# A change to a kernel

A Trainium2 kernel in raw Bass. Each change is traced through the code before it is run; then its result is given, and at the end why.

## The inputs

From the reference program:

~~~python
kernel_name = 'mk_perceiver_d1_seqx_r8_4dff60'
~~~

The reference program's inputs, by name, type and shape:

~~~text
x: float32 [64, 64, 128]
ctx_1024: float32 [64, 128, 128]
L0_xattn_Wq: float32 [128, 128]
L0_xattn_bq: float32 [128]
L0_xattn_Wk: float32 [128, 128]
L0_xattn_bk: float32 [128]
L0_xattn_Wv: float32 [128, 128]
L0_xattn_bv: float32 [128]
L0_xattn_Wo: float32 [128, 128]
L0_xattn_bo: float32 [128]
L0_xattn_gamma: float32 [128]
L0_xattn_beta: float32 [128]
L0_attn_Wq: float32 [128, 128]
L0_attn_bq: float32 [128]
L0_attn_Wk: float32 [128, 128]
L0_attn_bk: float32 [128]
L0_attn_Wv: float32 [128, 128]
L0_attn_bv: float32 [128]
L0_attn_Wo: float32 [128, 128]
L0_attn_bo: float32 [128]
L0_ffn_shared_w1: float32 [512, 128]
L0_ffn_shared_w2: float32 [128, 512]
L0_ffn_experts_w1: float32 [8, 512, 128]
L0_ffn_experts_w2: float32 [8, 128, 512]
L0_ffn_gate_w: float32 [8, 128]
~~~

## The kernel

This version passes the check below. Parts that the changes do not touch are left out, as marked.

~~~python
import numpy as np
import concourse.bass as bass
from concourse import mybir
from contextlib import ExitStack
F32 = mybir.dt.float32
F16 = mybir.dt.float16
BF16 = mybir.dt.bfloat16
U32 = mybir.dt.uint32
ALU = mybir.AluOpType
ACT = mybir.ActivationFunctionType
AX = mybir.AxisListType
B, S, SK, D = 64, 64, 128, 128
HEADS = 16
HD = D // HEADS
P = 128
EPS = 1e-5
E, HID = 8, 512
XSCALE = float(HD) ** -0.5
ASCALE = float(D) ** -0.5
MASKED = -1e30
CONSTS = 23
NT = B * S // P
HALVES = 16
PAIRS = 2
CB = 4
GROUPS = 4
JH = 4
UNITS = PAIRS * GROUPS
VW = 2 * HD + 1
NE = E + 1
CH = HID // P
GT = 4
FG = NT // GT
NK = NE * CH
RING = 4
ROWS = ["xbq", "xbk", "xbv", "xbo", "abq", "abk", "abv", "abo", "gamma", "beta"]
MATS = ["xWq", "xWk", "xWv", "xWo", "aWq", "aWk", "aWv", "aWo"]
MISC = [("xnT", 0, 1, 0), ("qk", 0, -2, 1),
# ... lines 39 to 44 left out
LAG = 2
ON_POOL = (1, 4, 6)
WSCALE = 256.0
SLOT_OF = {n: s for n, s, _, _ in MISC}
def valid(h):
    return not isinstance(h, int) or 0 <= h < HALVES
def need(eng, sem, value):
    if not isinstance(value, int) or value > 0:
        eng.wait_ge(sem, value)
def perceiver(nc, x, ctx, mats, rows, sw1, sw2, ew1, ew2, gate_w, out):
    es = ExitStack()
    with es:
        def sb(name, shape, dt=F32):
            return es.enter_context(nc.sbuf_tensor(name, shape, dt))
        def sem(name):
            return es.enter_context(nc.semaphore(name))
        attention = ExitStack()
        def asb(name, shape, dt=F32):
            return attention.enter_context(nc.sbuf_tensor(name, shape, dt))
        x_all = sb("x_all", [P, NT, D])
        x2T_hi = sb("x2T_hi", [P, NT * P], F16)
        x2T_lo = sb("x2T_lo", [P, NT * P], F16)
        ident = sb("ident", [P, P])
# ... lines 68 to 72 left out
        minus_half = sb("minus_half", [P, 2])
        eps2 = sb("eps2", [P, 2])
        scratch = sb("scratch", [P, 8])
# ... lines 76 to 83 left out
        iota8 = sb("iota8", [P, E])
        mat_in = asb("mat_in", [P, len(MATS), D])
        WT = asb("WT", [P, len(MATS), D])
        ctx_in = asb("ctx_in", [P, 2, CB, D])
        mv = asb("mv", [P, 4, 2, 2])
        st = asb("st", [P, 4, 2, 6])
        rstd = asb("rstd", [P, 4, 2])
# ... lines 91 to 109 left out
        OT = asb("OT", [P, 2 * P])
# ... lines 111 to 118 left out
        QT = asb("QT", [P, 2 * P])
        KT = asb("KT", [P, 2 * P])
# ... lines 121 to 128 left out
        AT = asb("AT", [P, 2 * P])
# ... lines 130 to 132 left out
        W1_hi = sb("W1_hi", [P, NE, HID], F16)
        W1_lo = sb("W1_lo", [P, NE, HID], F16)
        W2_hi = sb("W2_hi", [P, NE, CH, D], F16)
        W2_lo = sb("W2_lo", [P, NE, CH, D], F16)
# ... lines 137 to 140 left out
        g12 = sb("g12", [P, NT, 2])
        gtmp = sb("gtmp", [P, NT])
        oneh = sb("oneh", [P, NT, E])
        gates = sb("gates", [P, NT, E])
        h32 = [sb(f"h32_{r}", [P, GT * P]) for r in range(RING)]
        h_hi = [sb(f"h_hi{r}", [P, GT * P], F16) for r in range(RING)]
        h_lo = [sb(f"h_lo{r}", [P, GT * P], F16) for r in range(RING)]
        bank = [es.enter_context(nc.psum_tensor(f"bank{n}", [P, 512], F32)) for n in range(8)]
# ... lines 149 to 151 left out
        X_ps = bank[6:8]
        XB = {n: X_ps[b] for n, _, _, b in MISC}
        U_ps = bank[0:4]
        Y_ps = bank[4:7]
# ... lines 156 to 158 left out
        consts, consts_pool = sem("consts"), sem("consts_pool")
# ... lines 160 to 168 left out
        LN = ["x", "y", "x1", "x2"]
# ... lines 170 to 177 left out
        wt_pe, wt_hi, wt_lo = sem("wt_pe"), sem("wt_hi"), sem("wt_lo")
        lg_pe, lg_ev, gate_step, gate_exp = sem("lg_pe"), sem("lg_ev"), sem("gate_step"), sem("gate_exp")
        u_done, silu_done, hhi_done, hlo_done = sem("u_done"), sem("silu_done"), sem("hhi_done"), sem("hlo_done")
        d_done, acc_done = sem("d_done"), sem("acc_done")
# ... lines 182 to 186 left out
        def two_tiles(h):
            return slice(2 * h, 2 * h + 2) if isinstance(h, int) else bass.ds(h * 2, 2)
        def one_tile(h, t):
            return slice(2 * h + t, 2 * h + t + 1) if isinstance(h, int) else bass.ds(h * 2 + t, 1)
        def half_cols(h):
            return slice(2 * P * h, 2 * P * (h + 1)) if isinstance(h, int) else bass.ds(h * (2 * P), 2 * P)
        def all_steps(eng, step):
            for h in range(-2, 2):
                step(h, h % 2)
            with eng.Fori(1, (HALVES - 2) // 2) as i:
                step(i * 2, 0)
                step(i * 2 + 1, 1)
            for h in range(HALVES - 2, HALVES + 2):
                step(h, h % 2)
        def low_of(h, s):
            if s in ON_POOL:
                return p_lo_pool, h * len(ON_POOL) + ON_POOL.index(s) + 1
            others = [n for n in range(UNITS) if n not in ON_POOL]
            return p_lo_dve, h * len(others) + others.index(s) + 1
# ... lines 206 to 219 left out
        @block.sync
        def _(sp):
            for n, m in enumerate(mats):
                sp.dma_start(mat_in[:, n, :], m).then_inc(mats_in, 16)
            def load(h, r):
                tiles = two_tiles(h)
                batches = slice(CB * h, CB * h + CB) if isinstance(h, int) else bass.ds(h * CB, CB)
                need(sp, x_in, 16 * h)
                sp.dma_start(x_all[:, tiles, :], x_v[:, tiles, :]).then_inc(x_in, 16)
                need(sp, mm["ctxT"], h - 1)
                need(sp, ctx_loaded, 16 * h)
                sp.dma_start(ctx_in[:, r, :, :],
                             ctx_v[:, batches, :]).then_inc(ctx_loaded, 16)
            load(0, 0)
            load(1, 1)
            with sp.Fori(1, HALVES // 2) as i:
                load(i * 2, 0)
                load(i * 2 + 1, 1)
            for e in range(NE):
                w1 = ew1[e] if e < E else sw1
                w2 = ew2[e] if e < E else sw2
                if e > 0:
                    sp.wait_ge(wt_pe, 2 * e - 1)
                sp.dma_start(w_in[:, 0, :, :], w1.rearrange("(c p) d -> p c d", p=P)).then_inc(w_loaded[0], 16)
                if e > 0:
                    sp.wait_ge(wt_pe, 2 * e)
                sp.dma_start(w_in[:, 1, :, :], w2.rearrange("d (c h) -> d c h", h=P)).then_inc(w_loaded[1], 16)
            with sp.Fori(0, FG) as i:
                tiles = bass.ds(i * GT, GT)
                sp.wait_ge(acc_done, (i + 1) * (1 + GT * E))
                sp.dma_start(out_v[:, tiles, :], x_all[:, tiles, :]).then_inc(stored, 16)
            sp.wait_ge(stored, 16 * FG)
        @block.gpsimd
        def _(pool):
# ... lines 254 to 279 left out
            def root(n, h):
                i = LN.index(n)
                pool.wait_ge(stat[n], h * 4 + 4)
                need(pool, normed[n], h * 2)
                pool.tensor_tensor(vpe[:, i, :], mv[:, i, :, 1], eps2[:, :], ALU.add).then_inc(vpe_done[n], 1)
                pool.wait_ge(vpe_done[n], h + 1)
                pool.tensor_tensor(rstd[:, i, :], vpe[:, i, :], minus_half[:, :], ALU.pow).then_inc(rstd_done[n], 1)
# ... lines 287 to 329 left out
        @block.scalar
        def _(act):
# ... lines 332 to 343 left out
            def col(name):
                n = ROWS.index(name)
                return vec[:, n:n + 1]
            def evacuate(name, h, dst, src, func=ACT.Copy, **kw):
                act.wait_ge(mm[name], h + 1)
                act.activation(dst, src, func, **kw).then_inc(ev[name], 1)
# ... lines 350 to 416 left out
            act.wait_ge(gate_step, 1)
            act.activation(gtmp[:, :], g12[:, :, 0], ACT.Exp).then_inc(gate_exp, 1)
            for n in range(2 * NE):
                act.wait_ge(wt_pe, n + 1)
                dst = (W1_hi[:, n // 2, :], W2_hi[:, n // 2, :, :])[n % 2]
                act.activation(dst, X_ps[n % 2][:, :], ACT.Copy, scale=WSCALE).then_inc(wt_hi, 1)
            def split(i, k):
                n = i * NK + k
                act.wait_ge(silu_done, n + 1)
                need(act, d_done, n - RING + 1)
                act.activation(h_hi[k % RING][:, :], h32[k % RING][:, :], ACT.Copy).then_inc(hhi_done, 1)
            def feed(i, last=False):
                for k in range(NK):
                    n = i * NK + k
                    act.wait_ge(u_done, n + 1)
                    need(act, hlo_done, n - RING + 1)
                    act.activation(h32[k % RING][:, :], U_ps[k % 4][:, :], ACT.Silu, scale=1.0 / WSCALE).then_inc(silu_done, 1)
                    split(i, k)
            feed(0)
            with act.Fori(1, FG) as i:
                feed(i)
        @block.vector
        def _(dve):
# ... lines 440 to 461 left out
            def normalise(n, h, src, dst):
                i = LN.index(n)
                dve.wait_ge(rstd_done[n], h + 1)
                dve.wait_ge(stat[n], h * 4 + 4)
                for t in range(2):
                    dve.tensor_scalar(dst[:, t, :], src[:, t, :], mv[:, i, t, 0:1], rstd[:, i, t:t + 1],
                                      ALU.subtract, ALU.mult).then_inc(normed[n], 1)
# ... lines 469 to 482 left out
            def step(h, r):
                a, b, c = h + 1, h - 1, h - 2
                for s in range(UNITS):
# ... lines 486 to 551 left out
                        statistics("x2", c, x_all[:, two_tiles(c), :])
# ... lines 553 to 563 left out
                        normalise("x2", c, x_all[:, two_tiles(c), :], x2n)
                    if s == 7 and valid(c):
# ... lines 566 to 588 left out
            for n in range(2):
                dst = (gates, oneh)[n]
                dve.tensor_tensor(dst[:, :, :], iota8[:, :].unsqueeze(1).broadcast_to([P, NT, E]),
                                  idxf[:, :, n].unsqueeze(2).broadcast_to([P, NT, E]), ALU.is_equal).then_inc(gate_step, 1)
            dve.wait_ge(gate_step, 7)
            for n in range(2):
                dst = (gates, oneh)[n]
                dve.tensor_tensor(dst[:, :, :], dst[:, :, :],
                                  g12[:, :, n].unsqueeze(2).broadcast_to([P, NT, E]), ALU.mult).then_inc(gate_step, 1)
            dve.wait_ge(gate_step, 9)
            dve.tensor_tensor(gates[:, :, :], gates[:, :, :], oneh[:, :, :], ALU.add).then_inc(gate_step, 1)
            dve.wait_ge(gate_step, 10)
            dve.tensor_scalar(gates[:, :, :], gates[:, :, :], 1.0 / WSCALE, None, ALU.mult).then_inc(gate_step, 1)
            for n in range(2 * NE):
                dve.wait_ge(wt_hi, n + 1)
                lo = (W1_lo[:, n // 2, :], W2_lo[:, n // 2, :, :])[n % 2]
                hi = (W1_hi[:, n // 2, :], W2_hi[:, n // 2, :, :])[n % 2]
                src = X_ps[0][:, :] if n % 2 == 0 else X_ps[1][:, :].rearrange("p (c d) -> p c d", d=D)
                dve.scalar_tensor_tensor(lo, src, WSCALE, hi, ALU.mult, ALU.subtract).then_inc(wt_lo, 1)
            dve.wait_ge(gate_step, 11)
            def add_up(i, e):
                dve.wait_ge(d_done, i * NK + CH * (e + 1))
                base = i * (1 + GT * E)
                if e == 0:
                    tiles = x_all[:, bass.ds(i * GT, GT) if not isinstance(i, int) else slice(i * GT, (i + 1) * GT), :]
                    dve.scalar_tensor_tensor(tiles, Y_ps[0][:, :].rearrange("p (t d) -> p t d", d=D), 1.0 / WSCALE, tiles,
                                             ALU.mult, ALU.add).then_inc(acc_done, 1)
                    return
                dve.wait_ge(acc_done, base + 1 + GT * (e - 1))
                for t in range(GT):
                    tile = x_all[:, at(i * GT + t), :].rearrange("p t d -> p (t d)")
                    gate = gates[:, at(i * GT + t), e - 1]
                    last = dve.scalar_tensor_tensor(tile, Y_ps[e % 3][:, t * D:t * D + D], gate, tile,
                                                    ALU.mult, ALU.add)
                    last.then_inc(acc_done, 1)
            def at(n):
                return slice(n, n + 1) if isinstance(n, int) else bass.ds(n, 1)
            def feed(i):
                for k in range(NK):
                    n = i * NK + k
                    dve.wait_ge(hhi_done, n + 1)
                    need(dve, d_done, n - RING + 1)
                    dve.tensor_tensor(h_lo[k % RING][:, :], h32[k % RING][:, :], h_hi[k % RING][:, :],
                                      ALU.subtract).then_inc(hlo_done, 1)
                    if k % CH == 1 and k > CH:
                        add_up(i, k // CH - 1)
                add_up(i, NE - 1)
            feed(0)
            with dve.Fori(1, FG) as i:
                feed(i)
        @block.tensor
        def _(pe):
# ... lines 641 to 662 left out
            def W(name):
                return WT[:, MATS.index(name), :]
# ... lines 665 to 797 left out
            for n in range(2 * NE):
# ... lines 799 to 805 left out
            pe.wait_ge(wt_lo, 2 * NE)
            def cols(i):
                return slice(GT * P * i, GT * P * (i + 1)) if isinstance(i, int) else bass.ds(i * (GT * P), GT * P)
            def expert(n):
                return E if n == 0 else n - 1
            def up(i, k):
                n = i * NK + k
                e, c = expert(k // CH), k % CH
                need(pe, silu_done, n - 3)
                for m, (w, xx) in enumerate(((W1_hi, x2T_hi), (W1_hi, x2T_lo), (W1_lo, x2T_hi))):
                    last = pe.matmul(U_ps[k % 4][:, :], w[:, e, c * P:c * P + P], xx[:, cols(i)],
                                     start=(m == 0), stop=(m == 2))
                last.then_inc(u_done, 1)
            def down(i, k):
                n = i * NK + k
                ei, c = k // CH, k % CH
                e = expert(ei)
                if c == 0:
                    if ei < 3:
                        need(pe, acc_done, (i - 1) * (1 + GT * E) + 1 + GT * (ei + 6))
                    else:
                        pe.wait_ge(acc_done, i * (1 + GT * E) + 1 + GT * (ei - 3))
                pe.wait_ge(hhi_done, n + 1)
                pe.wait_ge(hlo_done, n + 1)
                for t in range(GT):
                    for m, (hh, w) in enumerate(((h_hi, W2_hi), (h_hi, W2_lo), (h_lo, W2_hi))):
                        last = pe.matmul(Y_ps[ei % 3][:, t * D:t * D + D], hh[k % RING][:, t * P:t * P + P], w[:, e, c, :],
                                         start=(c == 0 and t == 0 and m == 0),
                                         stop=(c == CH - 1 and t == GT - 1 and m == 2))
                last.then_inc(d_done, 1)
            AHEAD = 2
            def feed(i, more):
                for k in range(NK):
                    if k + AHEAD < NK:
                        up(i, k + AHEAD)
                    elif more:
                        up(i + 1, k + AHEAD - NK)
                    down(i, k)
            for k in range(AHEAD):
                up(0, k)
            feed(0, True)
            with pe.Fori(1, FG - 1) as i:
                feed(i, True)
            feed(FG - 1, False)
    return nc
_NAMES = {"xWq": "L0_xattn_Wq", "xWk": "L0_xattn_Wk", "xWv": "L0_xattn_Wv", "xWo": "L0_xattn_Wo",
# ... lines 852 to 855 left out
def kernel(**inputs):
# ... lines 857 to 860 left out
    for name, a in inputs.items():
        a = np.ascontiguousarray(a)
        arrays["in_" + name] = a
        aps[name] = nc.dram_tensor("in_" + name, a.shape, mybir.dt.from_np(a.dtype), kind="ExternalInput").ap()
    out = nc.dram_tensor("out_0", (B, S, D), F32, kind="ExternalOutput").ap()
# ... lines 866 to 871 left out
~~~

## The check

Each version is built for the chip and then run in the instruction-level simulator with its race detector on. The run must end, and the outputs must be finite and agree with the reference within bounds. A version can fail by a data race, a semaphore race, a deadlock, NaN or inf, wrong values, a read of memory that it has not written, or a refusal by the build. The simulator fills memory that was never written with NaN and refuses most reads of bytes that still belong to an earlier tile. The race detector takes semaphore waits and drains, with what follows from them, as order. Queue order serves between TensorE's matmuls and transposes, except in the row-tile case below; on another engine it does not order a compute instruction's write after an earlier compute instruction's read, whatever the distance. It also counts as data races, when nothing orders them, two engines on one PSUM bank and 32-partition quadrant, reads included; two matmuls from different row tiles of one tiling mode into one bank and quadrant; and two Pool instructions in which different Q7 cores both read or both write the same 16 partitions, the cores being counted from each operand's start partition. A wait on an engine's compute instruction covers its earlier compute instructions. Most reads of SBUF or PSUM bytes last written under another tensor's name are refused, padding included.

## Change 1, to the kernel above

~~~diff
--- before.py
+++ after.py
@@ -6,6 +6,7 @@
 F16 = mybir.dt.float16
 BF16 = mybir.dt.bfloat16
 U32 = mybir.dt.uint32
+I32 = mybir.dt.int32
 ALU = mybir.AluOpType
 ACT = mybir.ActivationFunctionType
 AX = mybir.AxisListType
@@ -18,7 +19,7 @@
 XSCALE = float(HD) ** -0.5
 ASCALE = float(D) ** -0.5
 MASKED = -1e30
-CONSTS = 23
+CONSTS = 57
 NT = B * S // P
 HALVES = 16
 PAIRS = 2
@@ -29,10 +30,23 @@
 VW = 2 * HD + 1
 NE = E + 1
 CH = HID // P
+RING = 4
 GT = 4
 FG = NT // GT
-NK = NE * CH
-RING = 4
+BEFORE = FG // 2
+BT = 2
+BR = BT * P
+U_N = GT * P
+BU = CH // 2
+T = B * S
+REGION = T + BR
+ROW = D + 2
+BLOCKS = -(-((2 * T + E * (BR - 1)) // BR) // 8) * 8
+LB = 8
+N0 = BEFORE * CH
+N1 = N0 + BLOCKS * BU
+NU = N1 + (FG - BEFORE) * CH
+NOWHERE = 1 << 20
 ROWS = ["xbq", "xbk", "xbv", "xbo", "abq", "abk", "abv", "abo", "gamma", "beta"]
 MATS = ["xWq", "xWk", "xWv", "xWo", "aWq", "aWk", "aWv", "aWo"]
 MISC = [("xnT", 0, 1, 0), ("qk", 0, -2, 1),
@@ -64,6 +78,7 @@
         x_all = sb("x_all", [P, NT, D])
         x2T_hi = sb("x2T_hi", [P, NT * P], F16)
         x2T_lo = sb("x2T_lo", [P, NT * P], F16)
+        rows_of = sb("rows_of", [P, NT, 2, ROW])
         ident = sb("ident", [P, P])
         neg_ident = sb("neg_ident", [P, P], BF16)
         ones_row = sb("ones_row", [1, P])
@@ -82,6 +97,15 @@
         gate_hi = sb("gate_hi", [P, E], F16)
         gate_lo = sb("gate_lo", [P, E], F16)
         iota8 = sb("iota8", [P, E])
+        before = sb("before", [P, P], F16)
+        ones16 = sb("ones16", [P, P], F16)
+        region = sb("region", [P, E])
+        block_no = sb("block_no", [1, BLOCKS + 1])
+        block_no_i = sb("block_no_i", [1, BLOCKS + 1], I32)
+        fills = sb("fills", [1, T // BR])
+        fills_i = sb("fills_i", [1, T // BR], I32)
+        upto = sb("upto", [1, E, E])
+        padding = sb("padding", [P, BT, ROW])
         mat_in = asb("mat_in", [P, len(MATS), D])
         WT = asb("WT", [P, len(MATS), D])
         ctx_in = asb("ctx_in", [P, 2, CB, D])
@@ -130,21 +154,46 @@
         x2n = asb("x2n", [P, 2, D])
         attention.close()
         w_in = sb("w_in", [P, 2, CH, P])
-        W1_hi = sb("W1_hi", [P, NE, HID], F16)
-        W1_lo = sb("W1_lo", [P, NE, HID], F16)
-        W2_hi = sb("W2_hi", [P, NE, CH, D], F16)
-        W2_lo = sb("W2_lo", [P, NE, CH, D], F16)
+        W1_hi = sb("W1_hi", [P, NE * HID], F16)
+        W1_lo = sb("W1_lo", [P, NE * HID], F16)
+        W2_hi = sb("W2_hi", [P, NE * HID], F16)
+        W2_lo = sb("W2_lo", [P, NE * HID], F16)
         lg = sb("lg", [P, NT, E])
         top = sb("top", [P, NT, 8])
         idx = sb("idx", [P, NT, 8], U32)
         idxf = sb("idxf", [P, NT, 2])
         g12 = sb("g12", [P, NT, 2])
         gtmp = sb("gtmp", [P, NT])
-        oneh = sb("oneh", [P, NT, E])
-        gates = sb("gates", [P, NT, E])
-        h32 = [sb(f"h32_{r}", [P, GT * P]) for r in range(RING)]
-        h_hi = [sb(f"h_hi{r}", [P, GT * P], F16) for r in range(RING)]
-        h_lo = [sb(f"h_lo{r}", [P, GT * P], F16) for r in range(RING)]
+        chosen = [sb(f"chosen{n}", [P, NT, E], F16) for n in range(2)]
+        either = sb("either", [P, NT, E], F16)
+        row_at = sb("row_at", [P, NT, E])
+        row_pick = sb("row_pick", [P, NT, E])
+        row_f = sb("row_f", [P, NT, 2])
+        row_no = sb("row_no", [P, 2, NT], U32)
+        per_tile = sb("per_tile", [P, E], F16)
+        load = sb("load", [1, E])
+        fill = sb("fill", [1, E, T // BR])
+        nblocks = sb("nblocks", [1, E])
+        last_block = sb("last_block", [1, E])
+        t88 = sb("t88", [1, E, E])
+        passed = sb("passed", [1, BLOCKS + 1, E])
+        t408 = sb("t408", [1, BLOCKS + 1, E])
+        b_exp = sb("b_exp", [1, BLOCKS + 1])
+        b_row = sb("b_row", [1, BLOCKS + 1])
+        b_first = sb("b_first", [1, BLOCKS + 1])
+        w_col = sb("w_col", [1, BLOCKS + 1], I32)
+        row0 = sb("row0", [1, BLOCKS + 1], I32)
+        pad0 = sb("pad0", [1, E], I32)
+        h32 = [sb(f"h32_{r}", [P, U_N]) for r in range(RING)]
+        h_hi = [sb(f"h_hi{r}", [P, U_N], F16) for r in range(RING)]
+        h_lo = [sb(f"h_lo{r}", [P, U_N], F16) for r in range(RING)]
+        xrow = [sb(f"xrow{r}", [P, BT, ROW]) for r in range(LB)]
+        xT_hi = [sb(f"xT_hi{r}", [P, BR], F16) for r in range(2)]
+        xT_lo = [sb(f"xT_lo{r}", [P, BR], F16) for r in range(2)]
+        y_sb = [sb(f"y_sb{r}", [P, BT, D]) for r in range(RING)]
+        yt = [sb(f"yt{r}", [P, 2, GT, D]) for r in range(2)]
+        listed = nc.dram_tensor("listed", (E * REGION + BR, ROW), F32).ap()
+        results = nc.dram_tensor("results", (2 * T, D), F32).ap()
         bank = [es.enter_context(nc.psum_tensor(f"bank{n}", [P, 512], F32)) for n in range(8)]
         T_ps = bank[0:2]
         M_ps = bank[2:4]
@@ -152,7 +201,8 @@
         X_ps = bank[6:8]
         XB = {n: X_ps[b] for n, _, _, b in MISC}
         U_ps = bank[0:4]
-        Y_ps = bank[4:7]
+        Y_ps = bank[4:6]
+        R_ps = bank[0]
         mats_in, rows_in, x_in, ctx_loaded = sem("mats_in"), sem("rows_in"), sem("x_in"), sem("ctx_loaded")
         w_loaded = [sem(f"w_loaded{r}") for r in range(2)]
         gate_loaded, gate_split = sem("gate_loaded"), sem("gate_split")
@@ -178,7 +228,16 @@
         wt_pe, wt_hi, wt_lo = sem("wt_pe"), sem("wt_hi"), sem("wt_lo")
         lg_pe, lg_ev, gate_step, gate_exp = sem("lg_pe"), sem("lg_ev"), sem("gate_step"), sem("gate_exp")
         u_done, silu_done, hhi_done, hlo_done = sem("u_done"), sem("silu_done"), sem("hhi_done"), sem("hlo_done")
-        d_done, acc_done = sem("d_done"), sem("acc_done")
+        d_done, y_done = sem("d_done"), sem("y_done")
+        picked, ranked, placed, padded = sem("picked"), sem("ranked"), sem("placed"), sem("padded")
+        table, tables_ready = sem("table"), sem("tables_ready")
+        row_step, rows_full = sem("row_step"), sem("rows_full")
+        listed_done = sem("listed_done")
+        loaded = [sem(f"loaded{r}") for r in range(LB)]
+        xT_pe, xT_hi_done, xT_lo_done = sem("xT_pe"), sem("xT_hi_done"), sem("xT_lo_done")
+        scattered = [sem(f"scattered{r}") for r in range(RING)]
+        yt_loaded = [sem(f"yt_loaded{r}") for r in range(2)]
+        yt_summed, routed_added = sem("yt_summed"), sem("routed_added")
         stored = sem("stored")
         block = es.enter_context(nc.Block())
         x_v = x.rearrange("(t two) s d -> (two s) t d", two=2)
@@ -217,6 +276,8 @@
                 if b == own and valid(hh):
                     eng.wait_ge(ev[n], (hh + 1) * (2 if n == "z" else 1))
                     return
+        def one(n):
+            return slice(n, n + 1) if isinstance(n, int) else bass.ds(n, 1)
         @block.sync
         def _(sp):
             for n, m in enumerate(mats):
@@ -244,9 +305,38 @@
                 if e > 0:
                     sp.wait_ge(wt_pe, 2 * e)
                 sp.dma_start(w_in[:, 1, :, :], w2.rearrange("d (c h) -> d c h", h=P)).then_inc(w_loaded[1], 16)
-            with sp.Fori(0, FG) as i:
-                tiles = bass.ds(i * GT, GT)
-                sp.wait_ge(acc_done, (i + 1) * (1 + GT * E))
+            sp.wait_ge(consts_pool, CONSTS)
+            sp.dma_start(listed[E * REGION:E * REGION + BR, :].rearrange("(a p) d -> p a d", p=P),
+                         padding[:, :, :]).then_inc(padded, 16)
+            sp.wait_ge(tables_ready, 3)
+            for e in range(E):
+                first = sp.value_load(pad0[0:1, e:e + 1], min_val=0, max_val=E * REGION - BR)
+                sp.dma_start(listed[bass.ds(first, BR), :].rearrange("(a p) d -> p a d", p=P),
+                             padding[:, :, :]).then_inc(padded, 16)
+            sp.wait_ge(padded, 16 * (E + 1))
+            sp.wait_ge(listed_done, 16 * 2 * NT)
+            def fetch(i):
+                for b in range(LB):
+                    need(sp, scattered[b % RING], i * (32 * LB // RING) + 32 * (b // RING - 1))
+                    first = sp.value_load(row0[0:1, one(i * LB + b)], min_val=0, max_val=E * REGION)
+                    sp.dma_start(xrow[b][:, :, :], listed[bass.ds(first, BR), :].rearrange("(a p) d -> p a d", p=P)
+                                 ).then_inc(loaded[b], 16)
+            fetch(0)
+            with sp.Fori(1, BLOCKS // LB) as i:
+                fetch(i)
+            for r in range(RING):
+                sp.wait_ge(scattered[r], 32 * (BLOCKS // RING))
+            res = results.rearrange("(n t p) d -> p n t d", p=P, n=2)
+            for g in range(FG):
+                if g >= 2:
+                    sp.wait_ge(routed_added, g - 1)
+                for n in range(2):
+                    sp.dma_start(yt[g % 2][:, n, :, :], res[:, n, g * GT:g * GT + GT, :]).then_inc(yt_loaded[g % 2], 16)
+            for g in range(FG):
+                tiles = slice(g * GT, g * GT + GT)
+                sp.wait_ge(routed_added, g + 1)
+                if g >= BEFORE:
+                    sp.wait_ge(y_done, BEFORE + BLOCKS + g - BEFORE + 1)
                 sp.dma_start(out_v[:, tiles, :], x_all[:, tiles, :]).then_inc(stored, 16)
             sp.wait_ge(stored, 16 * FG)
         @block.gpsimd
@@ -277,10 +367,30 @@
                 pool.memset(V_lo[r][:, :, 2 * HD:VW], 0.0).then_inc(consts_pool, 1)
             for e in range(E):
                 pool.memset(iota8[:, e:e + 1], float(e)).then_inc(consts_pool, 1)
+                pool.memset(region[:, e:e + 1], float(e * REGION)).then_inc(consts_pool, 1)
+                pool.memset(upto[:, e, 0:e + 1], 1.0).then_inc(consts_pool, 1)
+                if e < E - 1:
+                    pool.memset(upto[:, e, e + 1:E], 0.0).then_inc(consts_pool, 1)
+            pool.memset(ones16[:, :], 1.0).then_inc(consts_pool, 1)
+            pool.memset(padding[:, :, :], 0.0).then_inc(consts_pool, 1)
+            pool.memset(before[:, :], 1.0).then_inc(consts_pool, 1)
+            pool.iota(block_no_i[:, :], pattern=[[1, BLOCKS + 1]], base=0, channel_multiplier=0).then_inc(consts_pool, 1)
+            pool.iota(fills_i[:, :], pattern=[[BR, T // BR]], base=0, channel_multiplier=0).then_inc(consts_pool, 1)
+            for n in range(2):
+                pool.iota(rows_of[:, :, n, D:D + 1].bitcast(I32), pattern=[[P, NT], [0, 1]], base=n * T,
+                          channel_multiplier=1).then_inc(consts_pool, 1)
+            pool.wait_ge(consts_pool, CONSTS - 4)
+            pool.affine_select(out=before[:, :], in_=before[:, :], compare_op=ALU.is_gt, fill=0.0, base=0,
+                               pattern=[[1, P]], channel_multiplier=-1).then_inc(consts_pool, 1)
+            pool.memset(padding[:, :, D:D + 1].bitcast(I32), NOWHERE).then_inc(consts_pool, 1)
+            pool.tensor_copy(block_no[:, :], block_no_i[:, :]).then_inc(consts_pool, 1)
+            pool.tensor_copy(fills[:, :], fills_i[:, :]).then_inc(consts_pool, 1)
             def root(n, h):
                 i = LN.index(n)
                 pool.wait_ge(stat[n], h * 4 + 4)
                 need(pool, normed[n], h * 2)
+                if n == "x2":
+                    need(pool, rows_full, h * 2)
                 pool.tensor_tensor(vpe[:, i, :], mv[:, i, :, 1], eps2[:, :], ALU.add).then_inc(vpe_done[n], 1)
                 pool.wait_ge(vpe_done[n], h + 1)
                 pool.tensor_tensor(rstd[:, i, :], vpe[:, i, :], minus_half[:, :], ALU.pow).then_inc(rstd_done[n], 1)
@@ -327,6 +437,27 @@
                                            bcast[:, 3:4, :].broadcast_to([P, 2, D]), ALU.add).then_inc(xb_done, 1)
             pool.wait_ge(setup_dve, 3)
             all_steps(pool, step)
+            for n in range(2):
+                pool.wait_ge(placed, 2 + n)
+                for t in range(NT):
+                    pool.indirect_dma_start(out=listed[:, :], out_offset=bass.IndirectOffsetOnAxis(ap=row_no[:, n, t:t + 1], axis=0),
+                                            in_=rows_of[:, t, n, :], in_offset=None).then_inc(listed_done, 16)
+            def scatter(i):
+                for b in range(LB):
+                    pool.wait_ge(y_done, i * LB + BEFORE + b + 1)
+                    pool.tensor_tensor(scratch[:, 4:5], minus_half[:, 0:1], minus_half[:, 0:1], ALU.add)
+                    for t in range(BT):
+                        pool.indirect_dma_start(out=results[:, :],
+                                                out_offset=bass.IndirectOffsetOnAxis(ap=xrow[b][:, t, D:D + 1].bitcast(U32), axis=0),
+                                                in_=y_sb[b % RING][:, t, :], in_offset=None,
+                                                bounds_check=2 * T - 1, oob_is_err=False).then_inc(scattered[b % RING], 16)
+            scatter(0)
+            with pool.Fori(1, BLOCKS // LB) as i:
+                scatter(i)
+            for g in range(FG):
+                pool.wait_ge(yt_loaded[g % 2], 32 * (g // 2 + 1))
+                pool.tensor_tensor(yt[g % 2][:, 0, :, :], yt[g % 2][:, 0, :, :], yt[g % 2][:, 1, :, :],
+                                   ALU.add).then_inc(yt_summed, 1)
         @block.scalar
         def _(act):
             for n, v in enumerate(rows):
@@ -414,27 +545,44 @@
                         need(act, v_done, u - 3)
                         act.activation(p_hi[:, s % 4, :], p32[:, s % 2, :], ACT.Copy).then_inc(p_hi_done, 1)
             all_steps(act, step)
+            def weights_hi(n):
+                act.wait_ge(wt_pe, n + 1)
+                dst = (W1_hi, W2_hi)[n % 2]
+                act.activation(dst[:, n // 2 * HID:n // 2 * HID + HID], X_ps[n % 2][:, :], ACT.Copy, scale=WSCALE).then_inc(wt_hi, 1)
+            weights_hi(0)
+            weights_hi(1)
             act.wait_ge(gate_step, 1)
             act.activation(gtmp[:, :], g12[:, :, 0], ACT.Exp).then_inc(gate_exp, 1)
-            for n in range(2 * NE):
-                act.wait_ge(wt_pe, n + 1)
-                dst = (W1_hi[:, n // 2, :], W2_hi[:, n // 2, :, :])[n % 2]
-                act.activation(dst, X_ps[n % 2][:, :], ACT.Copy, scale=WSCALE).then_inc(wt_hi, 1)
-            def split(i, k):
-                n = i * NK + k
+            for n in range(2, 2 * NE):
+                weights_hi(n)
+            def unit(n, k):
+                act.wait_ge(u_done, n + 1)
+                need(act, hlo_done, n - RING + 1)
+                act.activation(h32[k % RING][:, :], U_ps[k % RING][:, :], ACT.Silu, scale=1.0 / WSCALE).then_inc(silu_done, 1)
                 act.wait_ge(silu_done, n + 1)
                 need(act, d_done, n - RING + 1)
                 act.activation(h_hi[k % RING][:, :], h32[k % RING][:, :], ACT.Copy).then_inc(hhi_done, 1)
-            def feed(i, last=False):
-                for k in range(NK):
-                    n = i * NK + k
-                    act.wait_ge(u_done, n + 1)
-                    need(act, hlo_done, n - RING + 1)
-                    act.activation(h32[k % RING][:, :], U_ps[k % 4][:, :], ACT.Silu, scale=1.0 / WSCALE).then_inc(silu_done, 1)
-                    split(i, k)
-            feed(0)
-            with act.Fori(1, FG) as i:
-                feed(i)
+            def block_in(j, b):
+                act.wait_ge(xT_pe, j + 1)
+                if not isinstance(j, int) or j > 1:
+                    act.wait_ge(u_done, j * BU + (N0 - 2 * BU + BU))
+                act.activation(xT_hi[b % 2][:, :], X_ps[b % 2][:, 0:BR], ACT.Copy).then_inc(xT_hi_done, 1)
+            def routed(i, end):
+                for b in range(LB):
+                    for q in range(BU):
+                        unit(i * (LB * BU) + N0 + b * BU + q, b * BU + q)
+                        if q == 0 and not (end and b == LB - 1):
+                            block_in(i * LB + b + 1, b + 1)
+            for n in range(N0):
+                unit(n, n)
+                if n == N0 - BU:
+                    block_in(0, 0)
+            routed(0, False)
+            with act.Fori(1, BLOCKS // LB - 1) as i:
+                routed(i, False)
+            routed(BLOCKS // LB - 1, True)
+            for n in range(N1, NU):
+                unit(n, n)
         @block.vector
         def _(dve):
             dve.wait_ge(consts_pool, CONSTS)
@@ -562,6 +710,11 @@
                     if s == 6 and valid(c):
                         need(dve, mm["x2T"], c)
                         normalise("x2", c, x_all[:, two_tiles(c), :], x2n)
+                        for t in range(2):
+                            dve.tensor_scalar(rows_of[:, one_tile(c, t), :, 0:D].rearrange("p t n d -> p (t n) d"),
+                                              x_all[:, one_tile(c, t), :].broadcast_to([P, 2, D]),
+                                              mv[:, 3, t, 0:1], rstd[:, 3, t:t + 1],
+                                              ALU.subtract, ALU.mult).then_inc(rows_full, 1)
                     if s == 7 and valid(c):
                         dve.wait_ge(x2T_hi_done, c + 1)
                         dve.tensor_tensor(x2T_lo[:, half_cols(c)], XB["x2T"][:, 0:2 * P],
@@ -587,55 +740,123 @@
             dve.tensor_tensor(g12[:, :, 1], g12[:, :, 0], gtmp[:, :], ALU.mult).then_inc(gate_step, 1)
             dve.wait_ge(gate_step, 5)
             for n in range(2):
-                dst = (gates, oneh)[n]
-                dve.tensor_tensor(dst[:, :, :], iota8[:, :].unsqueeze(1).broadcast_to([P, NT, E]),
+                dve.tensor_scalar(rows_of[:, :, n, D + 1:D + 2], g12[:, :, n:n + 1], 1.0 / WSCALE, None,
+                                  ALU.mult).then_inc(gate_step, 1)
+                dve.tensor_tensor(chosen[n][:, :, :], iota8[:, :].unsqueeze(1).broadcast_to([P, NT, E]),
                                   idxf[:, :, n].unsqueeze(2).broadcast_to([P, NT, E]), ALU.is_equal).then_inc(gate_step, 1)
-            dve.wait_ge(gate_step, 7)
+            dve.wait_ge(gate_step, 9)
+            dve.tensor_tensor(either[:, :, :], chosen[0][:, :, :], chosen[1][:, :, :], ALU.add).then_inc(picked, 1)
+            dve.wait_ge(picked, 1)
+            with nc.allow_low_precision(reason="counts up to 32 are exact"):
+                dve.tensor_reduce(per_tile[:, :], either[:, :, :].rearrange("p t e -> p e t"), AX.X, ALU.add).then_inc(picked, 1)
+            def weights_lo(n):
+                dve.wait_ge(wt_hi, n + 1)
+                part = slice(n // 2 * HID, n // 2 * HID + HID)
+                dve.scalar_tensor_tensor((W1_lo, W2_lo)[n % 2][:, part], X_ps[n % 2][:, :], WSCALE, (W1_hi, W2_hi)[n % 2][:, part],
+                                         ALU.mult, ALU.subtract).then_inc(wt_lo, 1)
+            weights_lo(0)
+            weights_lo(1)
+            dve.wait_ge(ranked, 1)
+            dve.tensor_tensor(row_at[:, :, :], R_ps[:, 0:NT * E].rearrange("p (t e) -> p t e", e=E),
+                              region[:, :].unsqueeze(1).broadcast_to([P, NT, E]), ALU.add).then_inc(placed, 1)
+            dve.tensor_copy(load[:, :], R_ps[0:1, NT * E:NT * E + E]).then_inc(table, 1)
+            dve.wait_ge(placed, 1)
             for n in range(2):
-                dst = (gates, oneh)[n]
-                dve.tensor_tensor(dst[:, :, :], dst[:, :, :],
-                                  g12[:, :, n].unsqueeze(2).broadcast_to([P, NT, E]), ALU.mult).then_inc(gate_step, 1)
-            dve.wait_ge(gate_step, 9)
-            dve.tensor_tensor(gates[:, :, :], gates[:, :, :], oneh[:, :, :], ALU.add).then_inc(gate_step, 1)
-            dve.wait_ge(gate_step, 10)
-            dve.tensor_scalar(gates[:, :, :], gates[:, :, :], 1.0 / WSCALE, None, ALU.mult).then_inc(gate_step, 1)
-            for n in range(2 * NE):
-                dve.wait_ge(wt_hi, n + 1)
-                lo = (W1_lo[:, n // 2, :], W2_lo[:, n // 2, :, :])[n % 2]
-                hi = (W1_hi[:, n // 2, :], W2_hi[:, n // 2, :, :])[n % 2]
-                src = X_ps[0][:, :] if n % 2 == 0 else X_ps[1][:, :].rearrange("p (c d) -> p c d", d=D)
-                dve.scalar_tensor_tensor(lo, src, WSCALE, hi, ALU.mult, ALU.subtract).then_inc(wt_lo, 1)
-            dve.wait_ge(gate_step, 11)
-            def add_up(i, e):
-                dve.wait_ge(d_done, i * NK + CH * (e + 1))
-                base = i * (1 + GT * E)
-                if e == 0:
-                    tiles = x_all[:, bass.ds(i * GT, GT) if not isinstance(i, int) else slice(i * GT, (i + 1) * GT), :]
-                    dve.scalar_tensor_tensor(tiles, Y_ps[0][:, :].rearrange("p (t d) -> p t d", d=D), 1.0 / WSCALE, tiles,
-                                             ALU.mult, ALU.add).then_inc(acc_done, 1)
-                    return
-                dve.wait_ge(acc_done, base + 1 + GT * (e - 1))
-                for t in range(GT):
-                    tile = x_all[:, at(i * GT + t), :].rearrange("p t d -> p (t d)")
-                    gate = gates[:, at(i * GT + t), e - 1]
-                    last = dve.scalar_tensor_tensor(tile, Y_ps[e % 3][:, t * D:t * D + D], gate, tile,
-                                                    ALU.mult, ALU.add)
-                    last.then_inc(acc_done, 1)
-            def at(n):
-                return slice(n, n + 1) if isinstance(n, int) else bass.ds(n, 1)
-            def feed(i):
-                for k in range(NK):
-                    n = i * NK + k
-                    dve.wait_ge(hhi_done, n + 1)
-                    need(dve, d_done, n - RING + 1)
-                    dve.tensor_tensor(h_lo[k % RING][:, :], h32[k % RING][:, :], h_hi[k % RING][:, :],
-                                      ALU.subtract).then_inc(hlo_done, 1)
-                    if k % CH == 1 and k > CH:
-                        add_up(i, k // CH - 1)
-                add_up(i, NE - 1)
-            feed(0)
-            with dve.Fori(1, FG) as i:
-                feed(i)
+                need(dve, row_step, 2 * n)
+                dve.tensor_tensor(row_pick[:, :, :], row_at[:, :, :], chosen[n][:, :, :], ALU.mult).then_inc(row_step, 1)
+                dve.wait_ge(row_step, 2 * n + 1)
+                dve.tensor_reduce(row_f[:, :, n], row_pick[:, :, :], AX.X, ALU.add).then_inc(row_step, 1)
+                dve.wait_ge(row_step, 2 * n + 2)
+                dve.tensor_copy(row_no[:, n, :], row_f[:, :, n]).then_inc(placed, 1)
+            dve.wait_ge(table, 1)
+            dve.tensor_tensor(fill[:, :, :], load[:, :].unsqueeze(2).broadcast_to([1, E, T // BR]),
+                              fills[:, :].unsqueeze(1).broadcast_to([1, E, T // BR]), ALU.is_gt).then_inc(table, 1)
+            dve.tensor_tensor(pad0[:, :], load[:, :], region[0:1, :], ALU.add).then_inc(tables_ready, 1)
+            dve.wait_ge(table, 2)
+            dve.tensor_reduce(nblocks[:, :], fill[:, :, :], AX.X, ALU.add).then_inc(table, 1)
+            dve.wait_ge(table, 3)
+            dve.tensor_tensor(t88[:, :, :], nblocks[:, :].unsqueeze(1).broadcast_to([1, E, E]), upto[:, :, :],
+                              ALU.mult).then_inc(table, 1)
+            dve.wait_ge(table, 4)
+            dve.tensor_reduce(last_block[:, :], t88[:, :, :], AX.X, ALU.add).then_inc(table, 1)
+            dve.wait_ge(table, 5)
+            dve.tensor_tensor(passed[:, :, :], block_no[:, :].unsqueeze(2).broadcast_to([1, BLOCKS + 1, E]),
+                              last_block[:, :].unsqueeze(1).broadcast_to([1, BLOCKS + 1, E]), ALU.is_ge).then_inc(table, 1)
+            dve.wait_ge(table, 6)
+            dve.tensor_reduce(b_exp[:, :], passed[:, :, :], AX.X, ALU.add).then_inc(table, 1)
+            dve.tensor_tensor(t408[:, :, :], passed[:, :, :], nblocks[:, :].unsqueeze(1).broadcast_to([1, BLOCKS + 1, E]),
+                              ALU.mult).then_inc(table, 1)
+            dve.wait_ge(table, 8)
+            dve.tensor_reduce(b_first[:, :], t408[:, :, :], AX.X, ALU.add).then_inc(table, 1)
+            dve.tensor_scalar(w_col[:, :], b_exp[:, :], float(HID), None, ALU.mult).then_inc(tables_ready, 1)
+            dve.wait_ge(table, 9)
+            dve.tensor_tensor(b_row[:, :], block_no[:, :], b_first[:, :], ALU.subtract).then_inc(table, 1)
+            dve.wait_ge(table, 10)
+            dve.tensor_scalar(b_first[:, :], b_exp[:, :], float(REGION), None, ALU.mult).then_inc(table, 1)
+            dve.wait_ge(table, 11)
+            dve.scalar_tensor_tensor(b_row[:, :], b_row[:, :], float(BR), b_first[:, :], ALU.mult, ALU.add).then_inc(table, 1)
+            dve.wait_ge(table, 12)
+            dve.tensor_scalar(row0[:, :], b_row[:, :], float(E * REGION), None, ALU.min).then_inc(tables_ready, 1)
+            for n in range(2, 2 * NE):
+                weights_lo(n)
+            def unit(n, k):
+                dve.wait_ge(hhi_done, n + 1)
+                need(dve, d_done, n - RING + 1)
+                dve.tensor_tensor(h_lo[k % RING][:, :], h32[k % RING][:, :], h_hi[k % RING][:, :],
+                                  ALU.subtract).then_inc(hlo_done, 1)
+            def block_in(j, b):
+                dve.wait_ge(xT_hi_done, j + 1)
+                dve.tensor_tensor(xT_lo[b % 2][:, :], X_ps[b % 2][:, 0:BR], xT_hi[b % 2][:, :],
+                                  ALU.subtract).then_inc(xT_lo_done, 1)
+            def block_out(i, b):
+                dve.wait_ge(d_done, i * (LB * BU) + N0 + b * BU + BU)
+                need(dve, scattered[b % RING], i * (32 * LB // RING) + 32 * (b // RING))
+                for t in range(BT):
+                    last = dve.tensor_scalar(y_sb[b % RING][:, t, :], Y_ps[b % 2][:, t * D:t * D + D],
+                                             xrow[b][:, t, D + 1:D + 2], None, ALU.mult)
+                last.then_inc(y_done, 1)
+            def shared_out(g):
+                dve.wait_ge(d_done, (N0 if g < BEFORE else N1) + (g % BEFORE + 1) * CH)
+                tiles = x_all[:, g * GT:g * GT + GT, :]
+                dve.scalar_tensor_tensor(tiles, Y_ps[g % 2][:, :].rearrange("p (t d) -> p t d", d=D), 1.0 / WSCALE, tiles,
+                                         ALU.mult, ALU.add).then_inc(y_done, 1)
+            def routed_in(g):
+                dve.wait_ge(yt_summed, g + 1)
+                dve.wait_ge(y_done, g + 1 + (BLOCKS if g >= BEFORE else 0))
+                tiles = x_all[:, g * GT:g * GT + GT, :]
+                dve.tensor_tensor(tiles, tiles, yt[g % 2][:, 0, :, :], ALU.add).then_inc(routed_added, 1)
+            def routed(i, first, end):
+                for b in range(LB):
+                    for q in range(BU):
+                        unit(i * (LB * BU) + N0 + b * BU + q, b * BU + q)
+                        if q == 0:
+                            if not (end and b == LB - 1):
+                                block_in(i * LB + b + 1, b + 1)
+                            if first and b == 0:
+                                shared_out(BEFORE - 1)
+                            else:
+                                block_out(i if b else i - 1, (b - 1) % LB)
+            for n in range(N0):
+                unit(n, n)
+                if n == N0 - BU:
+                    block_in(0, 0)
+                if n % CH == 0 and n > 0:
+                    shared_out(n // CH - 1)
+            routed(0, True, False)
+            with dve.Fori(1, BLOCKS // LB - 1) as i:
+                routed(i, False, False)
+            routed(BLOCKS // LB - 1, False, True)
+            adds = {CH + 1: 0, CH + 2: 1, CH + 3: 2, 2 * CH + 1: 3, 2 * CH + 2: 4, 2 * CH + 3: 5, 3 * CH + 1: 6}
+            for n in range(N1, NU):
+                unit(n, n)
+                if n == N1:
+                    block_out(BLOCKS // LB - 1, LB - 1)
+                elif (n - N1) % CH == 0:
+                    shared_out(BEFORE + (n - N1) // CH - 1)
+                if n - N1 in adds:
+                    routed_in(adds[n - N1])
+            shared_out(FG - 1)
+            routed_in(FG - 1)
         @block.tensor
         def _(pe):
             pe.wait_ge(consts_pool, CONSTS)
@@ -795,7 +1016,7 @@
                     last = pe.matmul(X_ps[0][:, t * E:t * E + E], part[:, t * P:t * P + P], g[:, :],
                                      start=(n == 0), stop=(n == 2))
             last.then_inc(lg_pe, 1)
-            for n in range(2 * NE):
+            def weights(n):
                 pe.wait_ge(w_loaded[n % 2], 16 * (n // 2 + 1))
                 if n == 0:
                     pe.wait_ge(lg_ev, 1)
@@ -803,50 +1024,105 @@
                 for c in range(CH):
                     last = pe.transpose(X_ps[n % 2][:, c * P:c * P + P], w_in[:, n % 2, c, :], ident[:, :])
                 last.then_inc(wt_pe, 1)
+            weights(0)
+            weights(1)
+            pe.wait_ge(picked, 1)
+            pe.matmul(R_ps[:, 0:NT * E], before[:, :], either[:, :, :].rearrange("p t e -> p (t e)"), start=True, stop=False)
+            for t in range(NT - 1):
+                pe.matmul(R_ps[:, (t + 1) * E:NT * E], ones16[:, :],
+                          either[:, t:t + 1, :].broadcast_to([P, NT - 1 - t, E]), start=False, stop=(t == NT - 2))
+            pe.wait_ge(picked, 2)
+            pe.matmul(R_ps[:, NT * E:NT * E + E], ones16[:, :], per_tile[:, :], start=True, stop=True).then_inc(ranked, 1)
+            for n in range(2, 2 * NE):
+                weights(n)
             pe.wait_ge(wt_lo, 2 * NE)
-            def cols(i):
-                return slice(GT * P * i, GT * P * (i + 1)) if isinstance(i, int) else bass.ds(i * (GT * P), GT * P)
-            def expert(n):
-                return E if n == 0 else n - 1
-            def up(i, k):
-                n = i * NK + k
-                e, c = expert(k // CH), k % CH
-                need(pe, silu_done, n - 3)
-                for m, (w, xx) in enumerate(((W1_hi, x2T_hi), (W1_hi, x2T_lo), (W1_lo, x2T_hi))):
-                    last = pe.matmul(U_ps[k % 4][:, :], w[:, e, c * P:c * P + P], xx[:, cols(i)],
-                                     start=(m == 0), stop=(m == 2))
+            pe.wait_ge(table, 1)
+            pe.wait_ge(placed, 1)
+            def up(n, k, w, xx, width):
+                need(pe, silu_done, n - RING + 1)
+                for c in range(U_N // width):
+                    for m, (ww, part) in enumerate(((W1_hi, 0), (W1_hi, 1), (W1_lo, 0))):
+                        last = pe.matmul(U_ps[k % RING][:, c * width:c * width + width], ww[:, w(c)], xx[part],
+                                         start=(m == 0), stop=(m == 2))
                 last.then_inc(u_done, 1)
-            def down(i, k):
-                n = i * NK + k
-                ei, c = k // CH, k % CH
-                e = expert(ei)
-                if c == 0:
-                    if ei < 3:
-                        need(pe, acc_done, (i - 1) * (1 + GT * E) + 1 + GT * (ei + 6))
-                    else:
-                        pe.wait_ge(acc_done, i * (1 + GT * E) + 1 + GT * (ei - 3))
+            def down(n, k, w, y, width, first, end):
                 pe.wait_ge(hhi_done, n + 1)
                 pe.wait_ge(hlo_done, n + 1)
-                for t in range(GT):
-                    for m, (hh, w) in enumerate(((h_hi, W2_hi), (h_hi, W2_lo), (h_lo, W2_hi))):
-                        last = pe.matmul(Y_ps[ei % 3][:, t * D:t * D + D], hh[k % RING][:, t * P:t * P + P], w[:, e, c, :],
-                                         start=(c == 0 and t == 0 and m == 0),
-                                         stop=(c == CH - 1 and t == GT - 1 and m == 2))
+                chunks, tiles = U_N // width, width // P
+                for c in range(chunks):
+                    for t in range(tiles):
+                        cols = slice(c * width + t * P, c * width + t * P + P)
+                        for m, (hh, ww) in enumerate(((h_hi, W2_hi), (h_hi, W2_lo), (h_lo, W2_hi))):
+                            last = pe.matmul(y[:, t * D:t * D + D], hh[k % RING][:, cols], ww[:, w(c)],
+                                             start=(first and c == 0 and t == 0 and m == 0),
+                                             stop=(end and c == chunks - 1 and t == tiles - 1 and m == 2))
                 last.then_inc(d_done, 1)
-            AHEAD = 2
-            def feed(i, more):
-                for k in range(NK):
-                    if k + AHEAD < NK:
-                        up(i, k + AHEAD)
-                    elif more:
-                        up(i + 1, k + AHEAD - NK)
-                    down(i, k)
-            for k in range(AHEAD):
-                up(0, k)
-            feed(0, True)
-            with pe.Fori(1, FG - 1) as i:
-                feed(i, True)
-            feed(FG - 1, False)
+            def shared_up(n):
+                g, c = (n // CH) if n < N0 else BEFORE + (n - N1) // CH, n % CH
+                tokens = slice(g * GT * P, (g + 1) * GT * P)
+                up(n, n, lambda _: slice(E * HID + c * P, E * HID + c * P + P), (x2T_hi[:, tokens], x2T_lo[:, tokens]), U_N)
+            def shared_down(n):
+                g, c = (n // CH) if n < N0 else BEFORE + (n - N1) // CH, n % CH
+                if c == 0:
+                    need(pe, y_done, g - 1 + (BLOCKS if n >= N1 else 0))
+                down(n, n, lambda _: slice(E * HID + c * P, E * HID + c * P + P), Y_ps[g % 2], U_N, c == 0, c == CH - 1)
+            def block_rows(j, b, i):
+                need(pe, xT_lo_done, j - 1)
+                pe.wait_ge(loaded[b % LB], (i + b // LB) * 16 + 16)
+                for t in range(BT):
+                    last = pe.transpose(X_ps[b % 2][:, t * P:t * P + P], xrow[b % LB][:, t, 0:D], ident[:, :])
+                last.then_inc(xT_pe, 1)
+            def weights_of(j):
+                return pe.value_load(w_col[0:1, one(j)], min_val=0, max_val=E * HID)
+            def routed_up(i, b, q, col):
+                j = i * LB + b
+                if q == 0:
+                    pe.wait_ge(xT_hi_done, j + 1)
+                    pe.wait_ge(xT_lo_done, j + 1)
+                up(i * (LB * BU) + N0 + b * BU + q, b * BU + q, lambda c: bass.ds(col + (q * BU + c) * P, P),
+                   (xT_hi[b % 2][:, :], xT_lo[b % 2][:, :]), BR)
+            def routed_down(i, b, q, col):
+                if q == 0:
+                    pe.wait_ge(y_done, i * LB + BEFORE + b - 1)
+                down(i * (LB * BU) + N0 + b * BU + q, b * BU + q, lambda c: bass.ds(col + (q * BU + c) * P, P),
+                     Y_ps[b % 2], BR, q == 0, q == BU - 1)
+            def routed(i, end):
+                col = weights_of(i * LB)
+                for b in range(LB):
+                    final = end and b == LB - 1
+                    ahead = None if final else weights_of(i * LB + b + 1)
+                    for q in range(BU):
+                        if final:
+                            shared_up(N1 + q)
+                        else:
+                            routed_up(i, b + 1, q, ahead)
+                        if q == 0 and not (end and b >= LB - 2):
+                            block_rows(i * LB + b + 2, b + 2, i)
+                        routed_down(i, b, q, col)
+                    col = ahead
+            for n in range(BU):
+                shared_up(n)
+            for n in range(N0):
+                if n < N0 - BU:
+                    shared_up(n + BU)
+                else:
+                    if n == N0 - BU:
+                        pe.wait_ge(tables_ready, 2)
+                        ahead = weights_of(0)
+                    routed_up(0, 0, n - (N0 - BU), ahead)
+                if n == N0 - 2 * BU:
+                    block_rows(0, 0, 0)
+                if n == N0 - BU:
+                    block_rows(1, 1, 0)
+                shared_down(n)
+            routed(0, False)
+            with pe.Fori(1, BLOCKS // LB - 1) as i:
+                routed(i, False)
+            routed(BLOCKS // LB - 1, True)
+            for n in range(N1, NU):
+                if n + BU < NU:
+                    shared_up(n + BU)
+                shared_down(n)
     return nc
 _NAMES = {"xWq": "L0_xattn_Wq", "xWk": "L0_xattn_Wk", "xWv": "L0_xattn_Wv", "xWo": "L0_xattn_Wo",
           "aWq": "L0_attn_Wq", "aWk": "L0_attn_Wk", "aWv": "L0_attn_Wv", "aWo": "L0_attn_Wo",
~~~

### Trace

1. Hunks in order.
- Constants: `CONSTS` 57, new `BT`, `BR`, `U_N`, `REGION`, `ROW`, `BLOCKS`, `N0`, `N1`, `NU`.
- SBUF: `rows_of`, masks, block tables; `W1_*`/`W2_*` flattened; `gates` and `oneh` dropped; `xrow`, `xT_*`, `y_sb`, `yt` added; DRAM `listed` and `results`.
- PSUM: `Y_ps` becomes banks 4 and 5, `R_ps` is bank 0.
- Semaphores: `y_done` replaces `acc_done`; 28 more added.
- SP: padding writes, block fetches, reload of results, stores.
- Pool: constants, a `rows_full` wait, two scatters, sums of `yt`.
- ACT, DVE, PE: routed blocks instead of all experts on all tokens.

2. Constants. T=4096, BR=256, REGION=4352. The bound (8192+8·255)//256=39 rounds up to BLOCKS=40. N0=16, N1=16+80=96, NU=112. Added `consts_pool` increments: region 8, upto 8+7, three memsets, two iotas, two `rows_of` iotas, four late ones: 34, and 23+34=57. `wait_ge(consts_pool, CONSTS - 4)` is 53, exactly what precedes the last four, so the overwrite of `padding[:, :, D:D+1]` follows its memset.

3. SBUF space. Visible persistent growth is `rows_of` 32·2·130·4=33280 B plus about 2 KiB. After `attention.close()` the visible buffers come to roughly 93 KiB over some 75 KiB persistent, far under 208 KiB. The attention total cannot be formed from the printed lines.

4. `rows_full`. Does the added read of `mv[:, 3, t]` and `rstd[:, 3, t]` race with their next writers? Pool's `root` has `need(pool, rows_full, h * 2)` before touching `rstd`. `statistics` is partly left out, so its `mv` write cannot be checked line by line; the count `h * 4 + 4` on `stat` is seen. Pool's new wait cannot cycle: DVE issues `rows_full` for h-1 before the next x2 statistics.

5. Ranking. `affine_select` keeps 1 where m-p>0, so `before` gives an exclusive prefix within a tile. The `ones16` matmuls add tile t into columns from (t+1)·8. The first matmul, with `start=True`, covers all 256 columns, so later ones accumulate. The last one, at columns 256..263, clears the bank's bits but not its data, which is how the Trainium skill's PSUM page describes a first matmul; nothing accumulates there afterwards. Bank 0 is reused by `U_ps[0]`: PE waits `table` 1 and `placed` 1, DVE's two reads of `R_ps`.

6. Can the early `weights_hi(0)` and `weights_hi(1)` deadlock? ACT needs `wt_pe` 2, and PE gets there with `lg_ev` and the loads only. Then `gate_exp` goes out, DVE reaches `picked`, then `weights_lo(0)`, `weights_lo(1)`, then `ranked`. PE issues the ranking before `weights(2)`. No cycle in printed lines; lines inside `weights` and the gate steps are partly left out.

7. Gate steps: 5, then two per n, hence 9; the wait is 9. `placed`: row_at 1, row_no 2 and 3; Pool's `pool.wait_ge(placed, 2 + n)` covers the earlier DVE writes of `rows_of` too.

8. Block tables. `table` runs load 1, fill 2, nblocks 3, t88 4, last_block 5, passed 6, b_exp 7, t408 8, b_first 9, b_row 10, b_first again 11, b_row again 12. Each consumer waits for its producer; the rewrite of `b_first` waits 10, after its reader. For j past the total, `b_exp`=8, so `w_col`=4096 (the shared weights, ending at 4608=9·512) and `row0` is clipped to 34816, the padding block. The largest `pad0` is 7·4352+4096=34560=E·REGION-BR, in bounds.

9. Is any listed row read unwritten? Expert e's blocks end at most 255 rows past its load, and 256 padding rows follow it. SP waits `padded` 144 and `listed_done` 1024 before `fetch(0)`. Padding rows carry gate 0 and index 2^20, dropped by `bounds_check=2 * T - 1`. Every (n, token) index n·4096+128t+p occurs once, so `results` is full; its reload view `(n t p)` matches.

10. Rings. `xrow[b]`: trip i waits `scattered[b % 4]` ≥ 64i+32(b//4-1). For i=1, b=5 that is 64, two blocks of 32 (blocks 1 and 5); block 5 was the slot's user. `y_sb`: block 8i+b waits 64i+32(b//4), all earlier uses of the slot. Block j+4 scatters only after that wait, so each `scattered` level has one meaning. `loaded[b]` reloads only after the scatter, and `yt_loaded` only after `routed_added`.

11. PSUM and xT reuse. `block_rows(j)` waits `xT_lo_done` j-1, the last reader of that `X_ps` bank. ACT `block_in(j)` waits `u_done` 2j+14: the ups of block j-2 end at 16+2(j-2)+2, equal. The ACT and DVE reads of one bank are ordered by `xT_hi_done`.

12. `Y_ps` reuse. `y_done` order is shared 1–4, blocks 5–44, shared 45–48. Block j waits j+3: block 0 waits 3 (shared 2, same bank), block 1 waits 4, block 20 waits 23 (block 18). Shared group 4 waits 43 (block 38), group 5 waits 44, group 6 waits 45. All match.

13. Values in `up` and `down`. In a routed unit two 256-column halves each start once; the second clear leaves finished data alone. In `down` only the first matmul starts the bank; t=1's columns find clear bits and overwrite. Chunk q·2+c agrees between W1 and W2. Scaling: Silu takes 1/256, the gate column another 1/256.

14. Deadlock over a middle block: PE order is up(j,0), block_rows(j+1), down(j-1,0), up(j,1), down(j-1,1). DVE at unit 2j needs block_rows(j+1), already issued, then down(j-1,1), which needs only earlier units. Last trip: b=7 uses `shared_up(N1+q)`, block_rows stops at 39, ACT and DVE skip `block_in` at the same place. Tail: `routed_in(0)` at unit N1+5 follows `block_out` of block 39, so the scatters can finish; SP's yt wait for g needs only `routed_added` g-1.

15. Pool's `scratch[:, 4:5]` write repeats with no wait. Is it a race? Both are writes by the same cores over the same partitions, and no later read of it is printed; the check names a write after a read, not this pair. A small doubt remains, as with whether the detector resolves indirect DRAM writes by real index; by index they are disjoint.

16. Step 4 corrected: two of the four `stat` counts must be stages before the `mv` write, and a wait on the current call's own DVE statistics would cover the earlier `rows_full`; the hidden body decides, but the counts point that way.

17. Weighing. No printed line yields a certain fault. The riskiest new access is the indirect scatter reading `xrow[b]` and `y_sb`, closed by `pool.wait_ge(y_done, i * LB + BEFORE + b + 1)` and the `scattered` waits of SP and DVE. A pass is expected; a data race is the main alternative.

Verdict before the run: it passes the check (chance of passing: 74 in 100).

### Result

The version deadlocked.

~~~text
DeadlockException: Deadlock detected!
simulate(): machine quiescent with 37 timeline(s) still parked — deadlock:
  core 0 I-10129: parked on SemWait { wait: SyncWait { sync_type: semaphore, id: 217, ant_name: Some("scattered0"), wait_mode: sem_ge_reg, wait_value: None, wait_reg: Some("SP_tmp_399") }, receive_overhead_ns: 0 }
  core 0 I-1268: parked on SemWait { wait: SyncWait { sync_type: semaphore, id: 196, ant_name: Some("y_done"), wait_mode: sem_ge_imm, wait_value: Some(5), wait_reg: None }, receive_overhead_ns: 35 }
  core 0 I-2191: parked on SemWait { wait: SyncWait { sync_type: semaphore, id: 191, ant_name: Some("u_done"), wait_mode: sem_ge_imm, wait_value: Some(9), wait_reg: None }, receive_overhead_ns: 4 }
  core 0 I-4090: parked on SemWait { wait: SyncWait { sync_type: semaphore, id: 195, ant_name: Some("d_done"), wait_mode: sem_ge_imm, wait_value: Some(20), wait_reg: None }, receive_overhead_ns: 7 }
  core 0 I-6923: parked on SemWait { wait: SyncWait { sync_type: semaphore, id: 194, ant_name: Some("hlo_done"), wait_mode: sem_ge_imm, wait_value: Some(6), wait_reg: None }, receive_overhead_ns: 29 }
[cut]
~~~

## Trying a fix

The vector engine is parked on `d_done` 20, the tensor engine on `hlo_done` 6, the scalar engine on `u_done` 9, Pool on `y_done` 5 and SP on `scattered0`. After `unit(4)`, vector calls `shared_out(0)`, whose wait is `(N0 if g < BEFORE else N1) + (g % BEFORE + 1) * CH`, 16 + 4 = 20. Group 0 ends with unit 3, so count 4 is due. Vector has issued five `hlo_done`, so `down(5)` stays parked after eight ups, and every other wait follows from that. The new `shared_out` line adds `N0`, the number of shared units that precede the blocks, though the first groups start at unit 0. A repair must give base 0 for `g < BEFORE`: waits 4, 8, 12 and 16. `N1` stays right for the later groups, and `block_out` rightly counts from `N0`.

~~~diff
--- before.py
+++ after.py
@@ -817,5 +817,5 @@
                 last.then_inc(y_done, 1)
             def shared_out(g):
-                dve.wait_ge(d_done, (N0 if g < BEFORE else N1) + (g % BEFORE + 1) * CH)
+                dve.wait_ge(d_done, (0 if g < BEFORE else N1) + (g % BEFORE + 1) * CH)
                 tiles = x_all[:, g * GT:g * GT + GT, :]
                 dve.scalar_tensor_tensor(tiles, Y_ps[g % 2][:, :].rearrange("p (t d) -> p t d", d=D), 1.0 / WSCALE, tiles,
~~~

`shared_out(0)` now waits for 4, reached by `down(3)`, which needs only `hlo_done` 4. Groups 1 to 3 wait for 8, 12 and 16, all before the vector engine's next unit is needed, and each count covers exactly the group's last matmul into its `Y_ps` bank. No space or semaphore total changes. The risk lies in what never ran: the indirect scatters into `results`, bounds handling and the tail. Their printed counts agree, so a pass is likely. Chance of passing: 85 in 100.

The patched version failed with a data race.

~~~text
RaceCondition: Single-core race (core 0)
WRITE(scratch) without proper synchronization with prior op WRITE(scratch) which is Pool instruction #400, but this WRITE is only synchronized with Pool instructions through #335.
Prior Instruction I-1268 :  PL TensorTensor wait:S[y_done]>=5 out=[dt.float32@scratch_set+4:[[8, 128], [1, 1]]] in=[dt.float32@minus_half_set:[[2, 128], [1, 1]], dt.float32@minus_half_set:[[2, 128], [1, 1]]] op=AluOpType.add 
Current Instruction I-1276 :  PL TensorTensor wait:S[y_done]>=6 out=[dt.float32@scratch_set+4:[[8, 128], [1, 1]]] in=[dt.float32@minus_half_set:[[2, 128], [1, 1]], dt.float32@minus_half_set:[[2, 128], [1, 1]]] op=AluOpType.add 
~~~

### A second try, on top of the first

The first cause was right: the deadlock over `d_done` is gone, and a data race that it hid now shows. Pool's `tensor_tensor` into `scratch[:, 4:5]` under the wait for `y_done` 6, block 1's, rewrites what the one under `y_done` 5, block 0's, wrote. That one is Pool instruction 400, and the later one is ordered only after Pool instructions through 335. The line, new with `scatter`, increments no semaphore, so `y_done`, counted by the vector engine, says nothing of it; step 15 raised this pair and leaned the wrong way. Every later block, in the loop too, repeats the slip. A repair can count each such write and wait for the previous one. Keeping the instruction leaves the `y_done` wait in front of the scatters as it stood; a semaphore `scratch_done` supplies the order.

~~~diff
--- before.py
+++ after.py
@@ -239,4 +239,5 @@
         yt_loaded = [sem(f"yt_loaded{r}") for r in range(2)]
         yt_summed, routed_added = sem("yt_summed"), sem("routed_added")
+        scratch_done = sem("scratch_done")
         stored = sem("stored")
         block = es.enter_context(nc.Block())
@@ -446,5 +447,6 @@
                 for b in range(LB):
                     pool.wait_ge(y_done, i * LB + BEFORE + b + 1)
-                    pool.tensor_tensor(scratch[:, 4:5], minus_half[:, 0:1], minus_half[:, 0:1], ALU.add)
+                    need(pool, scratch_done, i * LB + b)
+                    pool.tensor_tensor(scratch[:, 4:5], minus_half[:, 0:1], minus_half[:, 0:1], ALU.add).then_inc(scratch_done, 1)
                     for t in range(BT):
                         pool.indirect_dma_start(out=results[:, :],
~~~

Block n of the scatter waits for `scratch_done` n, which the n earlier writes supply, so no two writes of that column stay unordered and the wait cannot cycle. The first block skips it, as before. One semaphore is added; the ids in the first message reach 217 for `scattered0`, with few after it, against 256. The risk lies in later code that has not yet run: the indirect writes by register-held trips, the reload of `results` and the tail. A pass remains likely. Chance of passing: 77 in 100.

The patched version passed the check.

The run confirms both patches together; the patched version was not run on a chip. `scratch_done` cures the reported race with real order, for one more wait per block after the first. Both writes store the same value and no printed line reads it, so the order alone changes. On what is printed no result depends on that order, so this second patch meets the check's rule and mends no wrong value. The first forecast's "needs only `hlo_done` 4" leaves out that `down(3)` also waits for `hhi_done` 4, which the vector engine's own wait makes `hlo_done` 4 imply.

## Why change 1 failed

The deciding rule for the deadlock comes from the code: a wait must be reachable by increments that do not depend on it. Before the change, `add_up` waited for `i * NK + CH * (e + 1)`, one numbering that started at unit 0, so no phase base could be wrong. A chip would hang too: the Trainium skill's page on debugging hangs lists unsatisfiable semaphore waits as a cause.

The race, the second fault, rests on a rule of the check: the race detector takes semaphore waits and drains, with what follows from them, as order. Two writes of one range by Pool therefore need such a link even though they stand one behind the other in its queue. The kernel before the change had no `scatter`, and so no such repeated write there.

The trace in hindsight. No step evaluated `dve.wait_ge(d_done, (N0 if g < BEFORE else N1) + (g % BEFORE + 1) * CH)`. Step 12 recounted `y_done` and took its first increments, shared 1–4, as given without asking when `shared_out` may proceed. Step 14 tested a middle block, the last trip and the tail, but skipped the first `N0` units, where `if n % CH == 0 and n > 0:` calls `shared_out(0)` at n = 4. Putting g = 0 into the wait there settles it before any run.

Step 17's "No printed line yields a certain fault" is therefore false. The `y_done` counts of step 12 recount correctly, but the failing version never reaches the first of them.

Step 15 asked the right question about `scratch[:, 4:5]` and answered it by the cores and the missing reader. The check names a write after a read on queue order, but its list of what counts as order, semaphore waits and drains, leaves this pair of writes without any. The run of the first patch reported it, and the patched version orders it.

To carry over. When a loop over units is split into phases with a cumulative count, evaluate each completion wait at its first call and compare it with what its own engine has issued by then, the opening phase included. Under this check, order a repeated write on an engine other than TensorE too, by a semaphore wait, a drain or what follows from them, even where nothing reads it.
